# DLRM tower: embedding lookups, pairwise dot products, three-layer MLP

A Trainium2 kernel in raw Bass, and a series of changes to it. Each change is traced through the code, then its result is given.

The kernel scores 512 examples in four tiles of 128. Eight embedding fields are looked up by one-hot matmuls, with one-hot matrices built on the vector and scalar engines; the other eighteen are gathered by indirect DMAs into `got`, transposed in groups through `turn_ps` and moved into `vecs`. Per tile the tensor engine forms each example's Gram matrix in `gram_ps`, the vector engine transposes it into `zfull`, the scalar and vector engines copy the wanted products into `pairs`, and these are transposed through `zt_ps` into `zt` for the three dense layers. Each engine runs its own program; on the tensor, scalar and vector engines tile 0 is written out, tiles 1 and 2 run in a `Fori` loop, and the last tile is written out and split into early and late parts. Counting semaphores such as `turned`, `vecs_moved`, `gram_done`, `z_ready`, `zt_done` and `zt_ready` order the engines.

## The inputs

The reference program's inputs, by name, type and shape:

~~~text
r_dense_features: float32 [512, 128]
ids: int32 [512, 26]
tbl_0: float32 [125000, 128]
tbl_1: float32 [12500, 128]
tbl_2: float32 [1000, 128]
tbl_3: float32 [12500, 128]
tbl_4: float32 [1000, 128]
tbl_5: float32 [1250, 128]
tbl_6: float32 [1000, 128]
tbl_7: float32 [12500, 128]
tbl_8: float32 [1250, 128]
tbl_9: float32 [1250, 128]
tbl_10: float32 [12500, 128]
tbl_11: float32 [1250, 128]
tbl_12: float32 [1250, 128]
tbl_13: float32 [1000, 128]
tbl_14: float32 [1000, 128]
tbl_15: float32 [1250, 128]
tbl_16: float32 [1250, 128]
tbl_17: float32 [1000, 128]
tbl_18: float32 [1000, 128]
tbl_19: float32 [12500, 128]
tbl_20: float32 [1250, 128]
tbl_21: float32 [12500, 128]
tbl_22: float32 [12500, 128]
tbl_23: float32 [1000, 128]
tbl_24: float32 [1000, 128]
tbl_25: float32 [1250, 128]
W_top1: float32 [607, 512]
b_top1: float32 [512]
W_top2: float32 [512, 256]
b_top2: float32 [256]
W_top3: float32 [256, 1]
~~~

## The kernel

This version passes the check below.

~~~python
from contextlib import ExitStack
import numpy as np
import concourse.bass as bass
from concourse import mybir
F32 = mybir.dt.float32
F32R = mybir.dt.float32r
I32 = mybir.dt.int32
ALU = mybir.AluOpType
ACT = mybir.ActivationFunctionType
P = 128
BATCH, DIM, FIELDS = 512, 128, 26
TILES = BATCH // P
SLOTS = FIELDS + 1
H1, H2 = 512, 256
ONEHOT = [2, 4, 6, 13, 14, 17, 18, 23]
GATHERED = [f for f in range(FIELDS) if f not in ONEHOT]
NOH = len(ONEHOT)
FIXED = 1 + NOH
OH_ROWS = 1000
OH_PART = 125
OH_CH = OH_ROWS // OH_PART
OH_SPLIT = BATCH // 2
DVE_CH = [OH_CH - 1 - j % 2 for j in range(NOH)]
GROUP = [4, 3, 3, 3, 3, 2]
GROUPS = len(GROUP)
GROUP_AT = [sum(GROUP[:i]) for i in range(GROUPS + 1)]
LATE_GROUPS = 2
EARLY_GROUPS = GROUPS - LATE_GROUPS
EARLY = FIXED + GROUP_AT[EARLY_GROUPS]
LATE = SLOTS - EARLY
HALF = EARLY // 2
LATE_HALF = (LATE - 1) // 2
ZCH = 3
ZK = HALF * HALF
ZB = HALF * (HALF - 1)
ZL = LATE * EARLY
ZC = ZL + LATE * LATE_HALF
assert GROUP_AT[-1] == len(GATHERED) and GROUPS % 2 == 0 and GROUPS == NOH - 2
assert EARLY % 2 == 0 and LATE % 2 == 1 and ZC <= ZK <= P
Z_WRAP = EARLY
Z_LATE = Z_WRAP + HALF - 1
Z_LATE_WRAP = Z_LATE + LATE
Z_ROWS = Z_LATE_WRAP + LATE_HALF
Z_STEPS = 4
ETS = SLOTS + 1
BLK = 32
QUADS = P // BLK
NT1, NT2 = H1 // P, H2 // P
def slot_fields():
    return [0] + [1 + f for f in ONEHOT] + [1 + f for f in GATHERED]
def w1_pair_rows():
    chunks = [
        [(f, f + step) for f in range(HALF) for step in range(1, HALF + 1)],
        [(f, (f + step) % EARLY) for f in range(HALF, EARLY) for step in range(1, HALF)],
        [(EARLY + k, f) for k in range(LATE) for f in range(EARLY)]
        + [(EARLY + k, EARLY + (k + step) % LATE) for k in range(LATE) for step in range(1, LATE_HALF + 1)],
    ]
    of = slot_fields()
    rows = []
    for chunk in chunks:
        rows.append([])
        for f, g in chunk:
            a, b = sorted((of[f], of[g]))
            if a == 0:
                rows[-1].append(DIM + b - 1)
            else:
                i, j = a - 1, b - 1
                rows[-1].append(DIM + FIELDS + i * FIELDS - i * (i + 1) // 2 + j - i - 1)
    return rows
def dlrm_tower(nc, ids, ids_oh, dense_t, oh_tables, tables, w1_pairs, w1_dense, w2, w3, b1, b2, ident, rows, out):
    ctx = ExitStack()
    with ctx:
        def sb(name, shape, dt=F32):
            return ctx.enter_context(nc.sbuf_tensor(name, shape, dt))
        def psum(name, shape):
            return ctx.enter_context(nc.psum_tensor(name, shape, F32))
        def sem(name):
            return ctx.enter_context(nc.semaphore(name))
        ids_sb = sb("ids_sb", [P, TILES * FIELDS], I32)
        ids_bc = sb("ids_bc", [OH_PART, NOH, BATCH], I32)
        ident_sb = sb("ident_sb", [P, P])
        rows_sb = sb("rows_sb", [OH_PART, 2 * OH_CH + 1])
        raw = sb("raw", [OH_PART, 2, OH_CH * DIM])
        hi = sb("hi", [OH_PART, 2, OH_CH, DIM], F32R)
        lo = sb("lo", [OH_PART, 2, OH_CH, DIM], F32R)
        onehot = sb("onehot", [OH_PART, 2, OH_CH, BATCH], F32R)
        dist = sb("dist", [OH_PART, BATCH])
        fixed = sb("fixed", [P, FIXED, BATCH])
        got = sb("got", [P, len(GATHERED), DIM])
        vecs = sb("vecs", [P, P, ETS])
        zfull = sb("zfull", [P, Z_ROWS, BLK])
        pairs = sb("pairs", [P, ZCH, ZK])
        zt = sb("zt", [ZK, ZCH, P])
        w1p_sb = sb("w1p_sb", [ZK, ZCH, H1])
        w1d_sb = sb("w1d_sb", [P, 2, H1])
        w1s_sb = sb("w1s_sb", [P, H1])
        w2_sb = sb("w2_sb", [P, NT1, H2])
        w3_sb = sb("w3_sb", [P, NT2])
        b1_sb = sb("b1_sb", [P, NT1])
        b2_sb = sb("b2_sb", [P, NT2])
        h1 = sb("h1", [P, NT1, P])
        h2 = sb("h2", [P, NT2, BATCH])
        y_sb = sb("y_sb", [P, TILES])
        turn_ps = [psum(f"turn_ps{i}", [P, 512]) for i in range(2)]
        gram_ps = psum("gram_ps", [P, BLK, BLK])
        zt_ps = psum("zt_ps", [P, 512])
        h1_ps = [psum(f"h1_ps{i}", [P, 512]) for i in range(2)]
        h2_ps = psum("h2_ps", [P, 512])
        h2_at = [h2_ps[:, 0:P], h1_ps[0][:, 0:P]]
        y_ps = zt_ps[:, ZCH * P:ZCH * P + TILES]
        ids_in = sem("ids_in")
        rows_in = sem("rows_in")
        bc_in = [sem(f"bc_in{j}") for j in range(NOH)]
        table_in = [sem(f"table_in{i}") for i in range(2)]
        ident_in = sem("ident_in")
        dense_in = sem("dense_in")
        weights_in = sem("weights_in")
        gathered = [sem(f"gathered{i}") for i in range(GROUPS)]
        hi_ready = sem("hi_ready")
        lo_ready = sem("lo_ready")
        oh_dve = sem("oh_dve")
        dist_ready = sem("dist_ready")
        oh_act = sem("oh_act")
        looked_up = sem("looked_up")
        fixed_ready = sem("fixed_ready")
        last_fixed = sem("last_fixed")
        turned = sem("turned")
        vecs_fixed = sem("vecs_fixed")
        vecs_moved = sem("vecs_moved")
        gram_cleared = sem("gram_cleared")
        gram_done = sem("gram_done")
        z_ready = sem("z_ready")
        pairs_padded = sem("pairs_padded")
        pairs_act = sem("pairs_act")
        pairs_dve = sem("pairs_dve")
        zt_done = sem("zt_done")
        zt_ready = sem("zt_ready")
        w1_summed = sem("w1_summed")
        h1_done = sem("h1_done")
        h1a_ready = sem("h1a_ready")
        h1b_ready = sem("h1b_ready")
        h2_done = sem("h2_done")
        h2_ready = sem("h2_ready")
        h2_far_ready = sem("h2_far_ready")
        y_done = sem("y_done")
        y_ready = sem("y_ready")
        out_done = sem("out_done")
        def walk(row, slot, count, steps):
            z = zfull[:]
            return bass.AP(z.tensor, z.offset + BLK * row + slot, [z.ap[0], [BLK + 1, count], [BLK, steps]])
        chunk0 = pairs[:, 0, :].rearrange("b (f s) -> b f s", s=HALF), walk(1, 0, HALF, HALF)
        chunk1 = pairs[:, 1, 0:ZB].rearrange("b (f s) -> b f s", s=HALF - 1), walk(HALF + 1, HALF, HALF, HALF - 1)
        late_early = pairs[:, 2, 0:ZL].rearrange("b (k f) -> b k f", f=EARLY), zfull[:, Z_LATE:Z_LATE + LATE, 0:EARLY]
        late_late = pairs[:, 2, ZL:ZC].rearrange("b (k s) -> b k s", s=LATE_HALF), walk(Z_LATE + 1, EARLY, LATE, LATE_HALF)
        block = ctx.enter_context(nc.Block())
        @block.sync
        def _(sp):
            sp.dma_start(ids_sb[:], ids).then_inc(ids_in, 16)
            for j in range(NOH):
                if j >= 2:
                    sp.wait_ge(lo_ready, j - 1)
                sp.dma_start(ids_bc[:, j, :], ids_oh[j:j + 1, :].to_broadcast([OH_PART, BATCH])).then_inc(bc_in[j], 16)
                if j >= 1:
                    sp.dma_start(raw[:, j % 2, :], oh_tables[j]).then_inc(table_in[j % 2], 16)
                if j == 1:
                    sp.dma_start(ident_sb[:], ident).then_inc(ident_in, 16)
            sp.dma_start(fixed[:, 0, :], dense_t).then_inc(dense_in, 16)
            for there, here in ((w1p_sb, w1_pairs), (w1d_sb, w1_dense), (w2_sb, w2), (w3_sb, w3), (b1_sb, b1), (b2_sb, b2)):
                sp.dma_start(there[:], here).then_inc(weights_in, 16)
            sp.wait_ge(y_ready, 1)
            sp.dma_start(out, y_sb[:]).then_inc(out_done, 16)
            sp.wait_ge(out_done, 16)
        @block.gpsimd
        def _(pool):
            pool.wait_ge(ids_in, 16)
            for t in range(TILES):
                for i in range(GROUPS):
                    if t > 0:
                        pool.wait_ge(turned, GROUPS * (t - 1) + i + 1)
                    for k in range(GROUP_AT[i], GROUP_AT[i + 1]):
                        at = t * FIELDS + GATHERED[k]
                        nc.gpsimd.indirect_dma_start(
                            out=got[:, k, :], out_offset=None, in_=tables[k],
                            in_offset=bass.IndirectOffsetOnAxis(ap=ids_sb[:, at:at + 1], axis=0),
                        ).then_inc(gathered[i], 16)
        @block.scalar
        def _(act):
            act.dma_start(rows_sb[:], rows).then_inc(rows_in, 16)
            act.dma_start(raw[:, 0, :], oh_tables[0]).then_inc(table_in[0], 16)
            def look_up(j):
                if j < NOH:
                    act.wait_ge(table_in[j % 2], 16 * (j // 2 + 1))
                    if j >= 2:
                        act.wait_ge(looked_up, j - 1)
                    nc.scalar.activation(hi[:, j % 2].rearrange("p c d -> p (c d)"), raw[:, j % 2, :],
                                         ACT.Copy).then_inc(hi_ready, 1)
                    act.wait_ge(bc_in[j], 16)
                    act.wait_ge(rows_in, 16)
                    for c in range(DVE_CH[j], OH_CH):
                        n = sum(OH_CH - m for m in DVE_CH[:j]) + c - DVE_CH[j]
                        if n > 0:
                            act.wait_ge(oh_act, n)
                        nc.scalar.activation(dist[:], ids_bc[:, j, :], ACT.Square,
                                             bias=rows_sb[:, OH_CH + c:OH_CH + c + 1]).then_inc(dist_ready, 1)
                        act.wait_ge(dist_ready, n + 1)
                        nc.scalar.activation(onehot[:, j % 2, c, :], dist[:], ACT.Relu,
                                             bias=rows_sb[:, 2 * OH_CH:], scale=-1.0).then_inc(oh_act, 1)
                if j >= 1:
                    act.wait_ge(looked_up, j)
                    nc.scalar.activation(fixed[:, j, :], h1_ps[(j - 1) % 2][:, 0:BATCH],
                                         ACT.Copy).then_inc(fixed_ready, 1)
            def move_group(t, i):
                act.wait_ge(turned, GROUPS * t + i + 1)
                nc.scalar.activation(
                    vecs[:, :, FIXED + GROUP_AT[i]:FIXED + GROUP_AT[i + 1]].rearrange("d b s -> d s b"),
                    turn_ps[i % 2][:, 0:GROUP[i] * P].rearrange("d (s b) -> d s b", s=GROUP[i]),
                    ACT.Copy).then_inc(vecs_moved, 1)
            def move_fixed(t):
                nc.scalar.activation(vecs[:, :, 0:FIXED].rearrange("d b s -> d s b"),
                                     fixed[:, :, bass.ds(t * P, P)], ACT.Copy).then_inc(vecs_fixed, 1)
            def relu_h1a(t):
                act.wait_ge(h1_done, 2 * t + 1)
                for n in range(NT1 // 2):
                    nc.scalar.activation(h1[:, n, :], h1_ps[0][:, n * P:(n + 1) * P], ACT.Relu,
                                         bias=b1_sb[:, n:n + 1]).then_inc(h1a_ready, 1)
            def relu_h2(t):
                act.wait_ge(h2_done, NT2 * t + 1)
                nc.scalar.activation(h2[:, 0, bass.ds(t * P, P)], h2_at[0], ACT.Relu, bias=b2_sb[:, 0:1]).then_inc(h2_ready, 1)
            def early_pairs(t):
                act.wait_ge(z_ready, Z_STEPS * t + 1)
                nc.scalar.activation(*chunk0, ACT.Copy).then_inc(pairs_act, 1)
            def late_pairs(t):
                act.wait_ge(z_ready, Z_STEPS * t + 3)
                nc.scalar.activation(*late_early, ACT.Copy).then_inc(pairs_act, 1)
            for j in range(NOH):
                look_up(j)
                if j >= 2:
                    move_group(0, j - 2)
            act.wait_ge(fixed_ready, NOH - 1)
            act.wait_ge(dense_in, 16)
            nc.scalar.activation(vecs[:, :, 0:NOH].rearrange("d b s -> d s b"), fixed[:, 0:NOH, 0:P],
                                 ACT.Copy).then_inc(vecs_fixed, 1)
            act.wait_ge(weights_in, 6 * 16)
            early_pairs(0)
            late_pairs(0)
            act.wait_ge(looked_up, NOH + 1)
            nc.scalar.activation(fixed[:, NOH, OH_SPLIT:], h1_ps[NOH % 2][:, 0:BATCH - OH_SPLIT],
                                 ACT.Copy).then_inc(fixed_ready, 1)
            act.wait_ge(gram_done, 1)
            move_group(1, 0)
            move_group(1, 1)
            act.wait_ge(fixed_ready, NOH)
            act.wait_ge(last_fixed, 1)
            with act.Fori(1, TILES - 1) as t:
                move_fixed(t)
                for i in range(2, GROUPS - 1):
                    move_group(t, i)
                relu_h1a(t - 1)
                move_group(t, GROUPS - 1)
                relu_h2(t - 1)
                early_pairs(t)
                late_pairs(t)
                act.wait_ge(gram_done, t + 1)
                move_group(t + 1, 0)
                move_group(t + 1, 1)
            move_fixed(TILES - 1)
            relu_h1a(TILES - 2)
            move_group(TILES - 1, 2)
            relu_h2(TILES - 2)
            move_group(TILES - 1, 3)
            for i in range(EARLY_GROUPS, GROUPS):
                move_group(TILES - 1, i)
                if i == GROUPS - 2:
                    early_pairs(TILES - 1)
            late_pairs(TILES - 1)
            relu_h1a(TILES - 1)
            relu_h2(TILES - 1)
            act.wait_ge(y_done, 1)
            nc.scalar.activation(y_sb[:], y_ps, ACT.Copy).then_inc(y_ready, 1)
        @block.vector
        def _(dve):
            nc.vector.memset(gram_ps[:], 0.0).then_inc(gram_cleared, 1)
            nc.vector.memset(pairs[:, 1, ZB:], 0.0).then_inc(pairs_padded, 1)
            nc.vector.memset(pairs[:, 2, ZC:], 0.0).then_inc(pairs_padded, 1)
            for j in range(NOH):
                dve.wait_ge(bc_in[j], 16)
                dve.wait_ge(rows_in, 16)
                if j >= 2:
                    dve.wait_ge(looked_up, j - 1)
                for c in range(DVE_CH[j]):
                    nc.vector.tensor_scalar(onehot[:, j % 2, c, :], ids_bc[:, j, :], rows_sb[:, c:c + 1], None,
                                            ALU.is_equal).then_inc(oh_dve, 1)
                    if c == 3:
                        dve.wait_ge(hi_ready, j + 1)
                        nc.vector.tensor_tensor(lo[:, j % 2].rearrange("p c d -> p (c d)"), raw[:, j % 2, :],
                                                hi[:, j % 2].rearrange("p c d -> p (c d)"),
                                                ALU.subtract).then_inc(lo_ready, 1)
            dve.wait_ge(looked_up, NOH)
            last_sums = h1_ps[(NOH - 1) % 2]
            nc.vector.tensor_copy(vecs[:, :, NOH], last_sums[:, 0:P]).then_inc(vecs_fixed, 1)
            nc.vector.tensor_copy(fixed[:, NOH, P:OH_SPLIT], last_sums[:, P:OH_SPLIT]).then_inc(last_fixed, 1)
            dve.wait_ge(weights_in, 6 * 16)
            nc.vector.tensor_tensor(w1s_sb[:], w1d_sb[:, 0, :], w1d_sb[:, 1, :], ALU.add).then_inc(w1_summed, 1)
            def turn_gram(rows, g0, g1):
                nc.vector.transpose(zfull[:, rows:rows + g1 - g0, :], gram_ps[:, :, g0:g1].rearrange("q b g -> q g b")
                                    ).then_inc(z_ready, 1)
            def early_products(t):
                dve.wait_ge(gram_done, t + 1)
                if not (isinstance(t, int) and t == 0):
                    dve.wait_ge(pairs_act, 2 * t)
                    dve.wait_ge(pairs_dve, 2 * t)
                    dve.wait_ge(zt_done, 2 * t)
                turn_gram(0, 0, EARLY)
                turn_gram(Z_WRAP, 0, HALF - 1)
            def late_products(t):
                if isinstance(t, int) and t == TILES - 1:
                    dve.wait_ge(gram_done, TILES + 1)
                turn_gram(Z_LATE, EARLY, SLOTS)
                turn_gram(Z_LATE_WRAP, EARLY, EARLY + LATE_HALF)
            def early_pairs(t):
                dve.wait_ge(z_ready, Z_STEPS * t + 2)
                nc.vector.tensor_copy(*chunk1).then_inc(pairs_dve, 1)
            def late_pairs(t):
                dve.wait_ge(z_ready, Z_STEPS * t + 4)
                nc.vector.tensor_copy(*late_late).then_inc(pairs_dve, 1)
            def zt_copy(t):
                dve.wait_ge(zt_done, 2 * t + 2)
                if not (isinstance(t, int) and t == 0):
                    dve.wait_ge(h1_done, 2 * t)
                nc.vector.tensor_copy(zt[:].rearrange("k c b -> k (c b)"), zt_ps[0:ZK, 0:ZCH * P]
                                      ).then_inc(zt_ready, 1)
            def relu_h1b(t):
                dve.wait_ge(h1_done, 2 * t + 2)
                if not (isinstance(t, int) and t == 0):
                    dve.wait_ge(h2_done, NT2 * t)
                for n in range(NT1 // 2, NT1):
                    m = n - NT1 // 2
                    nc.vector.tensor_scalar(h1[:, n, :], h1_ps[1][:, m * P:(m + 1) * P], b1_sb[:, n:n + 1], 0.0,
                                            ALU.add, ALU.max).then_inc(h1b_ready, 1)
            def relu_h2_far(t):
                dve.wait_ge(h2_done, NT2 * t + 2)
                nc.vector.tensor_scalar(h2[:, 1, bass.ds(t * P, P)], h2_at[1], b2_sb[:, 1:2], 0.0, ALU.add, ALU.max
                                        ).then_inc(h2_far_ready, 1)
            early_products(0)
            late_products(0)
            early_pairs(0)
            late_pairs(0)
            zt_copy(0)
            relu_h1b(0)
            with dve.Fori(1, TILES - 1) as t:
                early_products(t)
                late_products(t)
                early_pairs(t)
                late_pairs(t)
                relu_h2_far(t - 1)
                zt_copy(t)
                relu_h1b(t)
            relu_h2_far(TILES - 2)
            early_products(TILES - 1)
            early_pairs(TILES - 1)
            dve.wait_ge(zt_done, 2 * TILES - 1)
            dve.wait_ge(h1_done, 2 * (TILES - 1))
            nc.vector.tensor_copy(zt[:, 0:2, :].rearrange("k c b -> k (c b)"), zt_ps[0:ZK, 0:2 * P]).then_inc(zt_ready, 1)
            late_products(TILES - 1)
            late_pairs(TILES - 1)
            dve.wait_ge(zt_done, 2 * TILES)
            nc.vector.tensor_copy(zt[:, 2, :], zt_ps[0:ZK, 2 * P:3 * P]).then_inc(zt_ready, 1)
            relu_h1b(TILES - 1)
            relu_h2_far(TILES - 1)
        @block.tensor
        def _(pe):
            def look_up(j, bank, b0, b1):
                for c in range(OH_CH):
                    if c < DVE_CH[j]:
                        pe.wait_ge(oh_dve, sum(DVE_CH[:j]) + c + 1)
                    else:
                        pe.wait_ge(oh_act, sum(OH_CH - m for m in DVE_CH[:j]) + c - DVE_CH[j] + 1)
                    if c == 0:
                        pe.wait_ge(hi_ready, j + 1)
                    nc.tensor.matmul(bank[:, 0:b1 - b0], hi[:, j % 2, c, :], onehot[:, j % 2, c, b0:b1],
                                     start=(c == 0), stop=False)
                pe.wait_ge(lo_ready, j + 1)
                for c in range(OH_CH):
                    last = nc.tensor.matmul(bank[:, 0:b1 - b0], lo[:, j % 2, c, :], onehot[:, j % 2, c, b0:b1],
                                            start=False, stop=(c == OH_CH - 1))
                last.then_inc(looked_up, 1)
            def turn_group(t, i):
                pe.wait_ge(gathered[i], 16 * GROUP[i] * t + 16 * GROUP[i])
                if not (isinstance(t, int) and t == 0 and i < 2):
                    pe.wait_ge(vecs_moved, GROUPS * t + i - 1)
                for k in range(GROUP[i]):
                    last = nc.tensor.transpose(turn_ps[i % 2][:, k * P:(k + 1) * P], got[:, GROUP_AT[i] + k, :],
                                               ident_sb[:])
                last.then_inc(turned, 1)
            def gram(slots, columns, part=range(BLK)):
                for b in part:
                    for j in range(QUADS):
                        last = nc.tensor.matmul(gram_ps[BLK * j:BLK * j + slots, b, columns[0]:columns[1]],
                                                vecs[:, BLK * j + b, 0:slots],
                                                vecs[:, BLK * j + b, columns[0]:columns[1]], start=True, stop=True)
                if part[-1] == BLK - 1:
                    last.then_inc(gram_done, 1)
            def whole_gram(t):
                pe.wait_ge(vecs_fixed, t + 2)
                pe.wait_ge(vecs_moved, GROUPS * t + GROUPS)
                if not (isinstance(t, int) and t == 0):
                    pe.wait_ge(z_ready, Z_STEPS * t)
                gram(SLOTS, (0, SLOTS))
            def turn_pairs(t, chunks):
                for c in chunks:
                    pe.wait_ge(pairs_act if c == 0 else pairs_dve, 2 * t + 1 if c < 2 else 2 * t + 2)
                    if c == 2:
                        pe.wait_ge(pairs_act, 2 * t + 2)
                    last = nc.tensor.transpose(zt_ps[0:ZK, c * P:(c + 1) * P], pairs[:, c, :], ident_sb[:])
                    if c > 0:
                        last.then_inc(zt_done, 1)
            def layer1_dense(t):
                for n in range(NT1):
                    bank, col = h1_ps[n // 2], (n % 2) * P
                    nc.tensor.matmul(bank[:, col:col + P], w1s_sb[:, n * P:(n + 1) * P],
                                     fixed[:, 0, bass.ds(t * P, P)], start=(n % 2 == 0), stop=False,
                                     skip_group_check=True)
            def layer1_pairs(t, parts, chunks):
                pe.wait_ge(zt_ready, t + 2 if isinstance(t, int) and t == TILES - 1 and 2 in chunks else t + 1)
                for n in parts:
                    bank, col = h1_ps[n // 2], (n % 2) * P
                    for c in chunks:
                        last = nc.tensor.matmul(bank[:, col:col + P], w1p_sb[:, c, n * P:(n + 1) * P], zt[:, c, :],
                                                start=False, stop=(c == ZCH - 1), skip_group_check=True)
                    if n % 2 == 1 and 2 in chunks:
                        last.then_inc(h1_done, 1)
            def layer2(t, parts=range(NT2)):
                for m in parts:
                    for n in range(NT1):
                        if m == 0:
                            half = NT1 // 2
                            pe.wait_ge(h1a_ready if n < half else h1b_ready, half * t + n % half + 1)
                        last = nc.tensor.matmul(h2_at[m], w2_sb[:, n, m * P:(m + 1) * P],
                                                h1[:, n, :], start=(n == 0), stop=(n == NT1 - 1))
                    last.then_inc(h2_done, 1)
            def banks_free(t):
                pe.wait_ge(h2_ready, t + 1)
                pe.wait_ge(h2_far_ready, t + 1)
            def layer3(t):
                for m in range(NT2):
                    pe.wait_ge(h2_far_ready if m else h2_ready, t + 1)
                    last = nc.tensor.matmul(y_ps[:, t:t + 1], h2[:, m, t * P:(t + 1) * P], w3_sb[:, m:m + 1],
                                            start=(m == 0), stop=(m == NT2 - 1))
                if t == TILES - 1:
                    last.then_inc(y_done, 1)
            early = {1: [(0, 0)], 2: [(0, 1)], 3: [(0, 2)], 4: [(0, 3)], 5: [(0, 4)], 6: [(0, 5), (1, 0)]}
            for j in range(NOH - 1):
                if j >= 2:
                    pe.wait_ge(fixed_ready, j - 1)
                look_up(j, h1_ps[j % 2], 0, BATCH)
                if j == 0:
                    pe.wait_ge(ident_in, 16)
                for t, i in early.get(j, []):
                    turn_group(t, i)
            pe.wait_ge(fixed_ready, NOH - 2)
            look_up(NOH - 1, h1_ps[(NOH - 1) % 2], 0, OH_SPLIT)
            turn_group(1, 1)
            pe.wait_ge(gram_cleared, 1)
            pe.wait_ge(pairs_padded, 2)
            whole_gram(0)
            pe.wait_ge(fixed_ready, NOH - 1)
            look_up(NOH - 1, h1_ps[NOH % 2], OH_SPLIT, BATCH)
            turn_pairs(0, range(ZCH))
            pe.wait_ge(weights_in, 6 * 16)
            pe.wait_ge(w1_summed, 1)
            pe.wait_ge(fixed_ready, NOH)
            pe.wait_ge(last_fixed, 1)
            layer1_dense(0)
            with pe.Fori(1, TILES - 1) as t:
                turn_group(t, 2)
                turn_group(t, 3)
                layer1_pairs(t - 1, range(NT1 - 2), range(ZCH))
                turn_group(t, 4)
                layer1_pairs(t - 1, [NT1 - 2], range(ZCH))
                turn_group(t, 5)
                layer1_pairs(t - 1, [NT1 - 1], range(ZCH))
                whole_gram(t)
                layer2(t - 1)
                turn_group(t + 1, 0)
                turn_pairs(t, range(ZCH))
                turn_group(t + 1, 1)
                banks_free(t - 1)
                layer1_dense(t)
            last_tile = TILES - 1
            layer1_pairs(last_tile - 1, range(NT1), range(ZCH))
            turn_group(last_tile, 2)
            for t in range(TILES - 2):
                layer3(t)
            layer2(last_tile - 1, [0])
            turn_group(last_tile, 3)
            layer2(last_tile - 1, [1])
            pe.wait_ge(vecs_fixed, last_tile + 2)
            pe.wait_ge(vecs_moved, GROUPS * last_tile + EARLY_GROUPS)
            pe.wait_ge(z_ready, Z_STEPS * last_tile)
            gram(EARLY, (0, EARLY))
            turn_group(last_tile, 4)
            layer3(last_tile - 1)
            turn_group(last_tile, 5)
            turn_pairs(last_tile, [0, 1])
            pe.wait_ge(vecs_moved, GROUPS * TILES)
            pe.wait_ge(z_ready, Z_STEPS * last_tile + 2)
            gram(SLOTS, (0, SLOTS), range(BLK // 2))
            layer1_dense(last_tile)
            gram(SLOTS, (0, SLOTS), range(BLK // 2, BLK))
            layer1_pairs(last_tile, [0, 1], [0, 1])
            turn_pairs(last_tile, [2])
            layer1_pairs(last_tile, [2, 3], [0, 1])
            layer1_pairs(last_tile, range(NT1), [2])
            layer2(last_tile)
            layer3(last_tile)
def kernel(**inputs):
    import concourse.bacc as bacc
    from concourse.bass_utils import run_bass_kernel_spmd
    a = {k: np.asarray(v) for k, v in inputs.items()}
    ids = a["ids"]
    w1 = a["W_top1"]
    row_of = (OH_CH * np.arange(OH_PART)[:, None] + np.arange(OH_CH)[None, :]).astype(np.float32)
    rows = np.concatenate([row_of, -row_of, np.ones((OH_PART, 1), np.float32)], axis=1)
    w1_pairs = np.zeros((ZK, ZCH, H1), w1.dtype)
    for c, chunk in enumerate(w1_pair_rows()):
        w1_pairs[:len(chunk), c, :] = w1[chunk]
    arrays = {
        "ids": ids.reshape(P, TILES * FIELDS),
        "ids_oh": np.stack([ids[:, f].reshape(P, TILES).T.reshape(BATCH) for f in ONEHOT]),
        "dense_t": a["r_dense_features"].reshape(P, TILES, DIM).transpose(2, 1, 0).reshape(DIM, BATCH),
        "oh_tables": np.stack([a[f"tbl_{f}"].reshape(OH_PART, OH_CH * DIM) for f in ONEHOT]),
        "w1_pairs": w1_pairs,
        "w1_dense": np.stack([w1[:DIM], w1[-DIM:]], axis=1),
        "w2": a["W_top2"].reshape(NT1, P, H2).transpose(1, 0, 2),
        "w3": a["W_top3"].reshape(NT2, P).T,
        "b1": a["b_top1"].reshape(NT1, P).T,
        "b2": a["b_top2"].reshape(NT2, P).T,
        "ident": np.eye(P, dtype=np.float32),
        "rows": rows,
    }
    for f in GATHERED:
        arrays[f"tbl_{f}"] = a[f"tbl_{f}"]
    arrays = {k: np.ascontiguousarray(v) for k, v in arrays.items()}
    nc = bacc.Bacc("TRN2", target_bir_lowering=False, num_devices=1)
    d = {k: nc.dram_tensor(k, v.shape, mybir.dt.from_np(v.dtype), kind="ExternalInput").ap()
         for k, v in arrays.items()}
    y = nc.dram_tensor("y", (BATCH, 1), F32, kind="ExternalOutput").ap()
    dlrm_tower(nc, d["ids"], d["ids_oh"], d["dense_t"], [d["oh_tables"][j] for j in range(NOH)],
               [d[f"tbl_{f}"] for f in GATHERED], d["w1_pairs"], d["w1_dense"], d["w2"], d["w3"],
               d["b1"], d["b2"], d["ident"], d["rows"], y.rearrange("(p t) o -> p (t o)", t=TILES))
    r = run_bass_kernel_spmd(nc, [arrays], core_ids=[0])
    return r.results[0]["y"]
~~~

## The check

Each version is built for the chip and then run in the instruction-level simulator with its race detector on. The run must end, and the outputs must be finite and agree with the reference within bounds. A version can fail by a data race (a PSUM bank conflict among them), a semaphore race, a deadlock, NaN or inf, wrong values, a read of memory that it has not written, or a refusal by the build. The simulator fills memory that was never written with NaN and refuses most reads of bytes that still belong to an earlier tile.

## Change 1, to the kernel above

~~~diff
--- before.py
+++ after.py
@@ -12,7 +12,7 @@
 TILES = BATCH // P
 SLOTS = FIELDS + 1
 H1, H2 = 512, 256
-ONEHOT = [2, 4, 6, 13, 14, 17, 18, 23]
+ONEHOT = [2, 4, 6, 13, 14, 17, 18, 23, 24]
 GATHERED = [f for f in range(FIELDS) if f not in ONEHOT]
 NOH = len(ONEHOT)
 FIXED = 1 + NOH
@@ -21,7 +21,7 @@
 OH_CH = OH_ROWS // OH_PART
 OH_SPLIT = BATCH // 2
 DVE_CH = [OH_CH - 1 - j % 2 for j in range(NOH)]
-GROUP = [4, 3, 3, 3, 3, 2]
+GROUP = [3, 3, 3, 3, 3, 2]
 GROUPS = len(GROUP)
 GROUP_AT = [sum(GROUP[:i]) for i in range(GROUPS + 1)]
 LATE_GROUPS = 2
@@ -35,7 +35,7 @@
 ZB = HALF * (HALF - 1)
 ZL = LATE * EARLY
 ZC = ZL + LATE * LATE_HALF
-assert GROUP_AT[-1] == len(GATHERED) and GROUPS % 2 == 0 and GROUPS == NOH - 2
+assert GROUP_AT[-1] == len(GATHERED) and GROUPS % 2 == 0 and GROUPS <= NOH - 2
 assert EARLY % 2 == 0 and LATE % 2 == 1 and ZC <= ZK <= P
 Z_WRAP = EARLY
 Z_LATE = Z_WRAP + HALF - 1
@@ -234,7 +234,7 @@
                 nc.scalar.activation(*late_early, ACT.Copy).then_inc(pairs_act, 1)
             for j in range(NOH):
                 look_up(j)
-                if j >= 2:
+                if 2 <= j < GROUPS + 2:
                     move_group(0, j - 2)
             act.wait_ge(fixed_ready, NOH - 1)
             act.wait_ge(dense_in, 16)
@@ -264,14 +264,12 @@
                 move_group(t + 1, 0)
                 move_group(t + 1, 1)
             move_fixed(TILES - 1)
+            for i in range(2, GROUPS - 1):
+                move_group(TILES - 1, i)
             relu_h1a(TILES - 2)
-            move_group(TILES - 1, 2)
+            move_group(TILES - 1, GROUPS - 1)
             relu_h2(TILES - 2)
-            move_group(TILES - 1, 3)
-            for i in range(EARLY_GROUPS, GROUPS):
-                move_group(TILES - 1, i)
-                if i == GROUPS - 2:
-                    early_pairs(TILES - 1)
+            early_pairs(TILES - 1)
             late_pairs(TILES - 1)
             relu_h1a(TILES - 1)
             relu_h2(TILES - 1)
@@ -313,8 +311,6 @@
                 turn_gram(0, 0, EARLY)
                 turn_gram(Z_WRAP, 0, HALF - 1)
             def late_products(t):
-                if isinstance(t, int) and t == TILES - 1:
-                    dve.wait_ge(gram_done, TILES + 1)
                 turn_gram(Z_LATE, EARLY, SLOTS)
                 turn_gram(Z_LATE_WRAP, EARLY, EARLY + LATE_HALF)
             def early_pairs(t):
@@ -355,16 +351,12 @@
                 relu_h2_far(t - 1)
                 zt_copy(t)
                 relu_h1b(t)
+            early_products(TILES - 1)
+            late_products(TILES - 1)
+            early_pairs(TILES - 1)
+            late_pairs(TILES - 1)
             relu_h2_far(TILES - 2)
-            early_products(TILES - 1)
-            early_pairs(TILES - 1)
-            dve.wait_ge(zt_done, 2 * TILES - 1)
-            dve.wait_ge(h1_done, 2 * (TILES - 1))
-            nc.vector.tensor_copy(zt[:, 0:2, :].rearrange("k c b -> k (c b)"), zt_ps[0:ZK, 0:2 * P]).then_inc(zt_ready, 1)
-            late_products(TILES - 1)
-            late_pairs(TILES - 1)
-            dve.wait_ge(zt_done, 2 * TILES)
-            nc.vector.tensor_copy(zt[:, 2, :], zt_ps[0:ZK, 2 * P:3 * P]).then_inc(zt_ready, 1)
+            zt_copy(TILES - 1)
             relu_h1b(TILES - 1)
             relu_h2_far(TILES - 1)
         @block.tensor
@@ -421,7 +413,7 @@
                                      fixed[:, 0, bass.ds(t * P, P)], start=(n % 2 == 0), stop=False,
                                      skip_group_check=True)
             def layer1_pairs(t, parts, chunks):
-                pe.wait_ge(zt_ready, t + 2 if isinstance(t, int) and t == TILES - 1 and 2 in chunks else t + 1)
+                pe.wait_ge(zt_ready, t + 1)
                 for n in parts:
                     bank, col = h1_ps[n // 2], (n % 2) * P
                     for c in chunks:
@@ -448,7 +440,7 @@
                                             start=(m == 0), stop=(m == NT2 - 1))
                 if t == TILES - 1:
                     last.then_inc(y_done, 1)
-            early = {1: [(0, 0)], 2: [(0, 1)], 3: [(0, 2)], 4: [(0, 3)], 5: [(0, 4)], 6: [(0, 5), (1, 0)]}
+            early = {1: [(0, 0)], 2: [(0, 1)], 3: [(0, 2)], 4: [(0, 3)], 5: [(0, 4)], 6: [(0, 5), (1, 0)], 7: [(1, 1)]}
             for j in range(NOH - 1):
                 if j >= 2:
                     pe.wait_ge(fixed_ready, j - 1)
@@ -459,7 +451,6 @@
                     turn_group(t, i)
             pe.wait_ge(fixed_ready, NOH - 2)
             look_up(NOH - 1, h1_ps[(NOH - 1) % 2], 0, OH_SPLIT)
-            turn_group(1, 1)
             pe.wait_ge(gram_cleared, 1)
             pe.wait_ge(pairs_padded, 2)
             whole_gram(0)
@@ -487,30 +478,20 @@
                 banks_free(t - 1)
                 layer1_dense(t)
             last_tile = TILES - 1
-            layer1_pairs(last_tile - 1, range(NT1), range(ZCH))
             turn_group(last_tile, 2)
-            for t in range(TILES - 2):
+            turn_group(last_tile, 3)
+            layer1_pairs(last_tile - 1, range(NT1 - 2), range(ZCH))
+            turn_group(last_tile, 4)
+            layer1_pairs(last_tile - 1, [NT1 - 2], range(ZCH))
+            turn_group(last_tile, 5)
+            layer1_pairs(last_tile - 1, [NT1 - 1], range(ZCH))
+            whole_gram(last_tile)
+            layer2(last_tile - 1)
+            for t in range(TILES - 1):
                 layer3(t)
-            layer2(last_tile - 1, [0])
-            turn_group(last_tile, 3)
-            layer2(last_tile - 1, [1])
-            pe.wait_ge(vecs_fixed, last_tile + 2)
-            pe.wait_ge(vecs_moved, GROUPS * last_tile + EARLY_GROUPS)
-            pe.wait_ge(z_ready, Z_STEPS * last_tile)
-            gram(EARLY, (0, EARLY))
-            turn_group(last_tile, 4)
-            layer3(last_tile - 1)
-            turn_group(last_tile, 5)
-            turn_pairs(last_tile, [0, 1])
-            pe.wait_ge(vecs_moved, GROUPS * TILES)
-            pe.wait_ge(z_ready, Z_STEPS * last_tile + 2)
-            gram(SLOTS, (0, SLOTS), range(BLK // 2))
             layer1_dense(last_tile)
-            gram(SLOTS, (0, SLOTS), range(BLK // 2, BLK))
-            layer1_pairs(last_tile, [0, 1], [0, 1])
-            turn_pairs(last_tile, [2])
-            layer1_pairs(last_tile, [2, 3], [0, 1])
-            layer1_pairs(last_tile, range(NT1), [2])
+            turn_pairs(last_tile, range(ZCH))
+            layer1_pairs(last_tile, range(NT1), range(ZCH))
             layer2(last_tile)
             layer3(last_tile)
 def kernel(**inputs):
~~~

The change moves field 24 to the one-hot lookups, making `NOH` nine, shortens the first gather group, and runs the last tile as one unsplit pass on all three engines. Two things are to be checked: whether every `h1_ps` bank is copied out before its next lookup with `NOH` odd, and whether the new tail orders on the scalar, vector and tensor engines satisfy each other's waits.

`look_up(j, h1_ps[j % 2], 0, BATCH)` runs for `j` 0 to 7, from `j` = 2 on behind `pe.wait_ge(fixed_ready, j - 1)`. The scalar copy of lookup m raises `fixed_ready` to m + 1, so that count is the copy of lookup `j - 2`, the bank's previous user. Lookup 8 puts its first half in bank 0 behind count 7 and its second in `h1_ps[NOH % 2]`, bank 1, behind count 8: the copies of lookups 6 and 7. `layer1_dense(0)` waits for `fixed_ready` 9 and `last_fixed` 1, the last reads of both halves. Every bank is emptied before reuse.

In the tail, `turn_group` calls 2 to 5 need `vecs_moved` 19 to 22 besides their gathers, which tile 2's turns released, and `relu_h1a(TILES - 2)` does not stand before those moves. It stands before the move that makes `vecs_moved` 24 and needs `h1_done` 5, which `layer1_pairs(last_tile - 1, range(NT1 - 2), range(ZCH))` gives ahead of `whole_gram`. `whole_gram(last_tile)` needs `vecs_moved` 24 and `z_ready` 12 and gives `gram_done` 4, enough for the vector engine's products and pairs. `layer2(last_tile - 1)` gives `h2_done` 5 and 6, releasing both layer-2 relus; `layer3(2)` passes, and the scalar pairs follow. `turn_pairs` then makes `zt_done` 8, and the single `zt_copy` makes `zt_ready` 4, as `layer1_pairs` asks.

Verdict: it passes the check.

Result: the version passed the check.

## Change 2, on top of change 1

~~~diff
--- before.py
+++ after.py
@@ -451,6 +451,7 @@
                     turn_group(t, i)
             pe.wait_ge(fixed_ready, NOH - 2)
             look_up(NOH - 1, h1_ps[(NOH - 1) % 2], 0, OH_SPLIT)
+            turn_group(1, 1)
             pe.wait_ge(gram_cleared, 1)
             pe.wait_ge(pairs_padded, 2)
             whole_gram(0)
@@ -478,20 +479,30 @@
                 banks_free(t - 1)
                 layer1_dense(t)
             last_tile = TILES - 1
+            layer1_pairs(last_tile - 1, range(NT1), range(ZCH))
             turn_group(last_tile, 2)
+            for t in range(TILES - 2):
+                layer3(t)
+            layer2(last_tile - 1, [0])
             turn_group(last_tile, 3)
-            layer1_pairs(last_tile - 1, range(NT1 - 2), range(ZCH))
+            layer2(last_tile - 1, [1])
+            pe.wait_ge(vecs_fixed, last_tile + 2)
+            pe.wait_ge(vecs_moved, GROUPS * last_tile + EARLY_GROUPS)
+            pe.wait_ge(z_ready, Z_STEPS * last_tile)
+            gram(EARLY, (0, EARLY))
             turn_group(last_tile, 4)
-            layer1_pairs(last_tile - 1, [NT1 - 2], range(ZCH))
+            layer3(last_tile - 1)
             turn_group(last_tile, 5)
-            layer1_pairs(last_tile - 1, [NT1 - 1], range(ZCH))
-            whole_gram(last_tile)
-            layer2(last_tile - 1)
-            for t in range(TILES - 1):
-                layer3(t)
+            turn_pairs(last_tile, [0, 1])
+            pe.wait_ge(vecs_moved, GROUPS * TILES)
+            pe.wait_ge(z_ready, Z_STEPS * last_tile + 2)
+            gram(SLOTS, (0, SLOTS), range(BLK // 2))
             layer1_dense(last_tile)
-            turn_pairs(last_tile, range(ZCH))
-            layer1_pairs(last_tile, range(NT1), range(ZCH))
+            gram(SLOTS, (0, SLOTS), range(BLK // 2, BLK))
+            layer1_pairs(last_tile, [0, 1], [0, 1])
+            turn_pairs(last_tile, [2])
+            layer1_pairs(last_tile, [2, 3], [0, 1])
+            layer1_pairs(last_tile, range(NT1), [2])
             layer2(last_tile)
             layer3(last_tile)
 def kernel(**inputs):
~~~

The change splits the tensor engine's last tile into two `gram` passes and chunked `layer1_pairs` calls, and adds a `turn_group(1, 1)` after the last lookup's first half. Two things are to be checked: whether `turned` rises exactly once per group alongside the entry in `early`, and whether the `zt_ready` wait before `turn_pairs(last_tile, [2])` can be met by a `zt_copy` that waits on `zt_done`.

`NOH` is 9, so `for j in range(NOH - 1)` reaches 7, where `7: [(1, 1)]` in `early` issues `turn_group(1, 1)`. Tile 0's six groups and tile 1's group 0 have made `turned` 7; this call makes it 8. The added line issues the same group again after the last lookup's first half, making it 9.

Count 8 is what the gathers of tile 2, group 1 wait for: `GROUPS * (t - 1) + i + 1` is 6 + 1 + 1. The first call therefore releases DMAs into `got[:, 3:6, :]`. The second call reads those slots behind `gathered[1]` at 48 + 48 = 96, already met, and `vecs_moved` 6. Neither covers the new gathers, so read and write of `got` race.

The tail holds circular waits as well, one of them on `zt_ready`. `layer1_pairs(last_tile, [0, 1], [0, 1])` waits for `zt_ready` 4, which `zt_copy(TILES - 1)` raises only after `zt_done` 8; `turn_pairs(last_tile, [2])`, which supplies that 8, is queued behind the wait. This circle lies after the loop, so the race on `got` is met first.

Verdict: it fails with a data race.

Result: the version failed with a data race.

~~~text
RaceCondition: Single-core race (core 0)
READ(got) without proper synchronization with prior op WRITE(got) that updates gathered1 to 112, but this READ only waited on gathered1 >= 96. The prior op is SDMA packets on SWDGE queue 0 (qPoolDynamic) engines 0,1,2,3,4,5,6,7,8,9,10,11,12,13,14,15 (#37 on engine 0).
Prior Instruction I-212 :  PL DMACopy out=[dt.float32@got_set+384:[[2176, 128], [1, 128]]] in=[dt.float32@tbl_5_set:[[128, 1250], [1, 128]], dt.int32@ids_sb_set+57:[[104, 128], [1, 1]], R[Pool_last_index_210]] queue=qPoolDynamic mode=Copy oob_is_err=True cce_op=AluOpType.bypass single_packet=False ant_dge_precooked=False  update:S[gathered1]+=16
[cut]
~~~

## Change 3, on top of change 1

~~~diff
--- before.py
+++ after.py
@@ -464,34 +464,43 @@
             layer1_dense(0)
             with pe.Fori(1, TILES - 1) as t:
                 turn_group(t, 2)
+                turn_pairs(t - 1, range(ZCH))
                 turn_group(t, 3)
-                layer1_pairs(t - 1, range(NT1 - 2), range(ZCH))
                 turn_group(t, 4)
-                layer1_pairs(t - 1, [NT1 - 2], range(ZCH))
+                layer1_pairs(t - 1, range(NT1 - 1), range(ZCH))
                 turn_group(t, 5)
                 layer1_pairs(t - 1, [NT1 - 1], range(ZCH))
                 whole_gram(t)
                 layer2(t - 1)
                 turn_group(t + 1, 0)
-                turn_pairs(t, range(ZCH))
                 turn_group(t + 1, 1)
                 banks_free(t - 1)
                 layer1_dense(t)
             last_tile = TILES - 1
+            for t in range(TILES - 2):
+                layer3(t)
+            turn_pairs(last_tile - 1, range(ZCH))
+            layer1_pairs(last_tile - 1, range(NT1 - 1), range(ZCH))
             turn_group(last_tile, 2)
+            layer1_pairs(last_tile - 1, [NT1 - 1], range(ZCH))
             turn_group(last_tile, 3)
-            layer1_pairs(last_tile - 1, range(NT1 - 2), range(ZCH))
+            layer2(last_tile - 1)
+            pe.wait_ge(vecs_fixed, last_tile + 2)
+            pe.wait_ge(vecs_moved, GROUPS * last_tile + EARLY_GROUPS)
+            pe.wait_ge(z_ready, Z_STEPS * last_tile)
+            gram(EARLY, (0, EARLY))
             turn_group(last_tile, 4)
-            layer1_pairs(last_tile - 1, [NT1 - 2], range(ZCH))
+            layer3(last_tile - 1)
+            layer1_dense(last_tile)
             turn_group(last_tile, 5)
-            layer1_pairs(last_tile - 1, [NT1 - 1], range(ZCH))
-            whole_gram(last_tile)
-            layer2(last_tile - 1)
-            for t in range(TILES - 1):
-                layer3(t)
-            layer1_dense(last_tile)
-            turn_pairs(last_tile, range(ZCH))
-            layer1_pairs(last_tile, range(NT1), range(ZCH))
+            turn_pairs(last_tile, [0, 1])
+            pe.wait_ge(vecs_moved, GROUPS * TILES)
+            pe.wait_ge(z_ready, Z_STEPS * last_tile + 2)
+            gram(SLOTS, (0, SLOTS))
+            layer1_pairs(last_tile, [0, 1], [0, 1])
+            turn_pairs(last_tile, [2])
+            layer1_pairs(last_tile, [2, 3], [0, 1])
+            layer1_pairs(last_tile, range(NT1), [2])
             layer2(last_tile)
             layer3(last_tile)
 def kernel(**inputs):
~~~

The change moves `turn_pairs` for the previous tile to the start of each tensor loop pass and splits the last tile's `gram` and `layer1_pairs` work. Two things are to be checked: whether `zt_done` rises exactly twice per tile given the `turn_pairs(0, range(ZCH))` before the loop, and whether `late_products(TILES - 1)` reads `gram_ps` only after the second `gram` pass.

`turn_pairs(0, range(ZCH))` still stands before the loop and raises `zt_done` to 2, which releases `zt_copy(0)` to read `zt_ps`. In the loop's first pass `t` is 1, so `turn_pairs(t - 1, range(ZCH))` transposes tile 0 again and raises `zt_done` to 4. Tile 0 counts four times, not twice.

That second pass over `zt_ps` waits for `pairs_act` 1 and 2 and `pairs_dve` 1 and 2, all met before the loop. `turn_group(1, 2)` ahead of it waits for `gathered[2]` and `vecs_moved` 7. The count that marks the copy's end, `zt_ready`, is first awaited in the later `layer1_pairs`. So the tensor engine may write `zt_ps`, one 2 KiB bank, while the vector engine reads it; the PSUM page of the Trainium skill calls this a collision that raises a hardware error and can corrupt the read.

The last tile is faulty too: `gram(EARLY, (0, EARLY))` makes `gram_done` 4, `early_products` waits for 4, and `late_products` waits for nothing more. It also precedes the `early_pairs` whose `pairs_dve` 7 the tensor engine awaits in `turn_pairs(last_tile, [0, 1])`, ahead of the second `gram`, so it would read the late columns before that pass writes them. The loop's first pass comes earlier.

Verdict: it fails with a data race.

Result: the version failed with a data race.

~~~text
PsumBankConflict: PSUM bank conflict (core 0): PE WRITE(zt_ps) and the earlier DVE READ(zt_ps) both use PSUM bank 4, partitions 0-31, and nothing orders them: the earlier instruction is DVE instruction #81 and engine PE is only synchronized with DVE instructions through #80. Two engines may not access one 2048-byte PSUM bank within the same 32-partition quadrant at the same time, reads included and whether or not their bytes overlap (here partitions 0-120 on DVE and 0-120 on PE): the bank is one single-ported RAM per partition and the hardware does not arbitrate. On trn2 the NEFF runs to completion and NRT reports TRAINIUM_NC_ERROR_TYPE_PSUM_COLLISION (NRT_EXEC_COMPLETED_WITH_ERR, code 1004), a colliding read can return corrupted data and a colliding Activation or DVE write is mostly dropped; measured for every pairing of a PE write, an Activation read or write and a DVE read or write in one block, clean across quadrants and across banks. Order the two with a semaphore wait, or put them on different banks. (neuron-cc's scheduler fences such pairs, in a pass concourse does not run; Tile serializes the accesses to each PSUM bank.)
[cut]
~~~
